# A change to a kernel

A Trainium2 kernel in Tile for eight cores. Each change is traced through the code before it is run; then its result is given, and at the end why.

## The inputs

From the reference program:

~~~python
kernel_name = 'mk_xattn_ffn_d1_seqx_r4_ccf8cf'
~~~

The reference program's inputs, by name, type and shape, before any split over the cores:

~~~text
x: bfloat16 [4, 512, 512]
ctx_1024: bfloat16 [4, 512, 256]
L0_xattn_in_proj_w: bfloat16 [512, 256]
L0_xattn_conv_w: bfloat16 [512, 4]
L0_xattn_conv_b: bfloat16 [512]
L0_xattn_x_proj_w: bfloat16 [48, 512]
L0_xattn_dt_proj_w: bfloat16 [512, 16]
L0_xattn_dt_proj_b: bfloat16 [512]
L0_xattn_A_log: bfloat16 [512, 16]
L0_xattn_D: bfloat16 [512]
L0_ffn_w_gate: bfloat16 [2048, 512]
L0_ffn_w_up: bfloat16 [2048, 512]
L0_ffn_w_down: bfloat16 [512, 2048]
~~~

## The kernel

This version passes the check below.

~~~python
import concourse.bass as bass
from concourse import mybir
F32 = mybir.dt.float32
BF = mybir.dt.bfloat16
AF = mybir.ActivationFunctionType
ALU = mybir.AluOpType
PSUM = bass.MemoryType.PSUM
P = 128
L = 512
NS = 16
CH = 128
NCH = L // CH
SEG = CH + 2
HN = 8
TOK = 64
EPS = 1e-5
GROUPS = [list(range(8))]
def input_shard_spec():
    bat = ("core_a", "core_b")
    all8 = ("core_a", "core_b", "hbm")
    return {
        "x": (bat, None, None),
        "ctx_1024": (bat, None, None),
        "L0_xattn_dt_proj_w": ("hbm", None),
        "L0_xattn_dt_proj_b": ("hbm",),
        "L0_xattn_A_log": ("hbm", None),
        "L0_xattn_D": ("hbm",),
        "L0_ffn_w_gate": (all8, None),
        "L0_ffn_w_up": (all8, None),
        "L0_ffn_w_down": (None, all8),
    }
def kernel(tc, ins, outs):
    nc = tc.nc
    V, S, G, T, SP = nc.vector, nc.scalar, nc.gpsimd, nc.tensor, nc.sync
    out = outs[0]
    from contextlib import ExitStack
    with ExitStack() as es:
        sb = es.enter_context(tc.tile_pool(name="sb", bufs=1))
        w1 = es.enter_context(tc.tile_pool(name="w1", bufs=2))
        pp = es.enter_context(tc.tile_pool(name="pp", bufs=3, space=PSUM))
        py = es.enter_context(tc.tile_pool(name="py", bufs=2, space=PSUM))
        pf = es.enter_context(tc.tile_pool(name="pf", bufs=1, space=PSUM))
        es.enter_context(tc.manual_schedule())
        pr_es = ExitStack()
        pr = pr_es.enter_context(tc.tile_pool(name="pr", bufs=1))
        def t(shape, dt, name):
            return sb.tile(shape, dt, name=name)
        def tp(shape, dt, name):
            return pr.tile(shape, dt, name=name)
        def flat(x):
            return x[:].rearrange("p a b -> p (a b)")
        wgT = t([P, 8, 4 * 256], BF, "wgT")
        wuT = t([P, 8, 4 * 256], BF, "wuT")
        wdT = t([P, 8, 2 * 512], BF, "wdT")
        wgs = t([P, 4, 256], BF, "wgs")
        wus = t([P, 4, 256], BF, "wus")
        wds = t([P, 2, 512], BF, "wds")
        xsend = [t([P, 8, 32], BF, f"xsend{c}") for c in range(NCH)]
        xrecv = [t([P, 8, 32], BF, f"xrecv{c}") for c in range(NCH)]
        osend = [t([P, 256], BF, f"osend{c}") for c in range(NCH - 1)] + [t([TOK, 512], BF, "osend_l")]
        orecv = [t([P, 8, 256], BF, f"orecv{c}") for c in range(NCH - 1)] + [t([TOK, 8, 512], BF, "orecv_l")]
        shared = [wgT[:], wuT[:], wdT[:]] + [a[:] for a in xrecv] + [a[:] for a in orecv]
        ctx_sb = tp([P, 4, 256], BF, "ctx_sb")
        W_sb = tp([P, 4, 256], BF, "W_sb")
        cw_sb = tp([P, 4, 4], BF, "cw_sb")
        cb_sb = tp([P, 4], BF, "cb_sb")
        xp_sb = tp([P, 512], BF, "xp_sb")
        dtw_sb = tp([P, 2, P], BF, "dtw_sb")
        al_sb = tp([P, 2, NS], BF, "al_sb")
        dtb_sb = tp([P, 2], BF, "dtb_sb")
        D_sb = tp([P, 2], BF, "D_sb")
        xz = tp([P, 2, L], BF, "xz")
        xc = t([P, 4, 256], BF, "xc")
        wg_sb = tp([P, 2, 512], BF, "wg_sb")
        wu_sb = tp([P, 2, 512], BF, "wu_sb")
        wd_sb = t([P, 4, 256], BF, "wd_sb")
        ctx_src = ins["ctx_1024"][0].rearrange("(lb p) d -> p lb d", p=P)
        ones = t([P, P], BF, "ones")
        onesd = t([P, P], BF, "onesd")
        ident = t([P, P], BF, "ident")
        V.memset(ones[:], 1.0)
        G.affine_select(
            out=ident[:], in_=ones[:], compare_op=ALU.is_equal, fill=0.0, base=0,
            pattern=[[-1, P]], channel_multiplier=1,
        )
        G.memset(xp_sb[:], 0.0)
        G.memset(dtw_sb[:], 0.0)
        S.preload_act_table_set("exp_and_others")
        SP.dma_start(out=W_sb[:], in_=ins["L0_xattn_in_proj_w"][:, :].rearrange("(et p) d -> p et d", p=P))
        SP.dma_start(out=cw_sb[:], in_=ins["L0_xattn_conv_w"][:, :].rearrange("(et p) k -> p et k", p=P))
        SP.dma_start(out=ctx_sb[:], in_=ctx_src)
        SP.dma_start(out=al_sb[:], in_=ins["L0_xattn_A_log"][:, :].rearrange("(et p) n -> p et n", p=P))
        SP.dma_start(out=wg_sb[:], in_=ins["L0_ffn_w_gate"][:, :].rearrange("(hb p) d -> p hb d", p=P))
        SP.dma_start(out=xp_sb[0:48, :], in_=ins["L0_xattn_x_proj_w"][:, :])
        SP.dma_start(out=cb_sb[:], in_=ins["L0_xattn_conv_b"][:].rearrange("(et p) -> p et", p=P))
        SP.dma_start(out=dtw_sb[:, :, 0:16], in_=ins["L0_xattn_dt_proj_w"][:, :].rearrange("(et p) r -> p et r", p=P))
        SP.dma_start(out=dtb_sb[:], in_=ins["L0_xattn_dt_proj_b"][:].rearrange("(et p) -> p et", p=P))
        hs = SP.snap(SP.partition_id() % 2)
        SP.dma_start(
            out=xz[:], in_=ins["x"][0][bass.ds(hs * 256, 256), :].rearrange("(et p) l -> p et l", p=P)
        )
        hv = V.snap(V.partition_id() % 2)
        SP.dma_start(out=wu_sb[:], in_=ins["L0_ffn_w_up"][:, :].rearrange("(hb p) d -> p hb d", p=P))
        SP.dma_start(out=wd_sb[:], in_=ins["L0_ffn_w_down"][:, :].rearrange("(db p) h -> p db h", p=P))
        SP.dma_start(out=D_sb[:], in_=ins["L0_xattn_D"][:].rearrange("(et p) -> p et", p=P))
        SP.dma_start(
            out=xc[:], in_=ins["x"][0][:, bass.ds(hs * 256, 256)].rearrange("(lb p) e -> p lb e", p=P)
        )
        nsem = 3 + 2 * NCH
        cc = es.enter_context(tc.collective(replica_groups=GROUPS, shared_outs=shared, sems=nsem))
        sems = list(cc.sems)
        def bcast(dst, src, sem, **kw):
            inc = cc.remote_dma_broadcast_einops(dst, src, remote_sem=sem, **kw)
            cc.wait_inc(sem, inc, acquire=[dst])
        V.memset(onesd[:], 1.0 / 512.0)
        epst = t([P, 1], F32, "epst")
        V.memset(epst[:], EPS)
        nonesd = t([P, P], BF, "nonesd")
        V.memset(nonesd[:], -1.0 / 512.0)
        xin = tp([P, 4, 3 + L], BF, "xin")
        V.memset(xin[:, :, 0:3], 0.0)
        NAB = 4
        abuf = [t([P, HN, SEG], F32, f"abuf{i}") for i in range(NAB)]
        bbuf = [t([P, HN, SEG], BF, f"bbuf{i}") for i in range(NAB)]
        for i in range(NAB):
            G.memset(abuf[i][:, :, 0:2], 0.0)
            G.memset(bbuf[i][:, :, 0:2], 0.0)
        mhalf = t([P, 2], F32, "mhalf")
        G.memset(mhalf[:], -0.5)
        nb = [0]
        slots = [(pp, "pro"), (pp, "pro"), (pp, "pro"), (py, "y"), (py, "y"), (pf, "g"), (pf, "u"), (pf, "o")]
        def bank(shape, dt):
            pool, tag = slots[nb[0] % 8]
            nb[0] += 1
            return pool.tile(shape, dt, name="bk_" + tag, tag=tag)
        def transposes(blocks, ncols=1024):
            ps = bank([P, ncols], BF)
            for i, blk in enumerate(blocks):
                T.transpose(ps[:, i * P:(i + 1) * P], blk, ident[:])
            return ps
        ctxT = tp([P, 2, L], BF, "ctxT")
        WT = tp([P, 2, 512], BF, "WT")
        diagw = tp([P, 4, 4, P], BF, "diagw")
        xpT = tp([P, 4, P], BF, "xpT")
        dtT = tp([P, 256], BF, "dtT")
        u = t([P, 4, L], BF, "u")
        xdbl = t([P, L], BF, "xdbl")
        delta = t([P, 2, L], F32, "delta")
        du = t([P, 2, L], BF, "du")
        uown = t([P, 2, L], BF, "uown")
        Bbc = t([P, NCH, NS, CH], BF, "Bbc")
        Cbc = t([P, NCH, NS, CH], BF, "Cbc")
        bc_dram = nc.dram_tensor("bc_dram", [NCH, 32, CH], BF)
        HL = 256
        wps = bank([P, P], F32)
        for i in range(26):
            T.matmul(wps[:], ones[:], ones[:], start=True, stop=True)
        for e2 in range(2):
            ps = transposes([W_sb[:, et, db * P:(db + 1) * P] for db in range(2) for et in (2 * e2, 2 * e2 + 1)], 512)
            dst, src = WT[:, :, e2 * 256:e2 * 256 + 256], ps[:].rearrange("p (a b) -> p a b", a=2)
            if e2 == 0:
                S.copy(dst, src)
            else:
                V.tensor_copy(dst, src)
        for lh in range(2):
            ps = transposes([ctx_sb[:, lb, db * P:(db + 1) * P] for db in range(2) for lb in range(2 * lh, 2 * lh + 2)], 512)
            dst, src = ctxT[:, :, lh * 256:lh * 256 + 256], ps[:].rearrange("p (a b) -> p a b", a=2)
            if lh == 1:
                S.copy(dst, src)
            else:
                V.tensor_copy(dst, src)
        def taps(eng, et):
            for k in range(4):
                eng.tensor_scalar(diagw[:, et, k, :], ident[:], cw_sb[:, et, k:k + 1], None, ALU.mult)
        taps(V, 0)
        taps(V, 1)
        taps(G, 3)
        aexp = t([P, 2, NS], F32, "aexp")
        Aneg = t([P, 2, NS], F32, "Aneg")
        S.activation(aexp[:], al_sb[:], AF.Exp)
        G.tensor_scalar(Aneg[:], aexp[:], -1.0, None, ALU.mult)
        def inproj(l0):
            for e2 in range(2):
                ps = bank([P, 2, HL], F32)
                for e in range(2):
                    et = 2 * e2 + e
                    for db in range(2):
                        T.matmul(ps[:, e, :], WT[:, db, et * P:(et + 1) * P], ctxT[:, db, l0:l0 + HL], start=db == 0, stop=db == 1)
                dst = xin[:, 2 * e2:2 * e2 + 2, 3 + l0:3 + l0 + HL]
                if e2 == 0:
                    S.copy(dst, ps[:])
                else:
                    V.tensor_copy(dst, ps[:])
        cb_f = t([P, 4], F32, "cb_f")
        def conv(l0, e2):
            ps = bank([P, 2, HL], F32)
            for e in range(2):
                et = 2 * e2 + e
                for k in range(4):
                    T.matmul(ps[:, e, :], diagw[:, et, k, :], xin[:, et, l0 + k:l0 + k + HL], start=k == 0, stop=k == 3)
            for e in range(2):
                et = 2 * e2 + e
                S.activation(u[:, et, l0:l0 + HL], ps[:, e, :], AF.Silu, bias=cb_f[:, et:et + 1])
        inproj(0)
        taps(V, 2)
        inproj(256)
        S.preload_act_table_set("silu_and_others")
        V.tensor_copy(cb_f[:], cb_sb[:])
        ps = transposes([wg_sb[:, hb, db * P:(db + 1) * P] for db in range(4) for hb in range(2)])
        V.tensor_copy(flat(wgs), ps[:])
        bcast(wgT[:], flat(wgs), sems[0], repeat="R p f -> S p R f")
        ps = transposes([xp_sb[:, et * P:(et + 1) * P] for et in range(4)], 512)
        V.tensor_copy(flat(xpT), ps[:])
        ps = transposes([dtw_sb[:, et, :] for et in range(2)], 256)
        V.tensor_copy(dtT[:], ps[:])
        st = t([P, 2, 6], F32, "st")
        mv = t([P, 2, 2], F32, "mv")
        for et in range(2):
            V.bn_stats(st[:, et, :], xz[:, et, :])
        for et in range(2):
            V.bn_aggr(mv[:, et, :], st[:, et, :])
        ve = t([P, 2], F32, "ve")
        rstd = t([P, 2], F32, "rstd")
        V.tensor_scalar(ve[:], mv[:, :, 1], EPS, None, ALU.add)
        G.tensor_tensor(rstd[:], ve[:], mhalf[:, 0:2], ALU.pow)
        zt = tp([P, 2, L], BF, "zt")
        sz = t([P, 2, L], BF, "sz")
        dtb_f = t([P, 2], F32, "dtb_f")
        V.tensor_copy(dtb_f[:], dtb_sb[:])
        conv(0, 0)
        conv(0, 1)
        conv(256, 0)
        def xproj(l0):
            ps = bank([P, HL], F32)
            for et in range(4):
                T.matmul(ps[:], xpT[:, et, :], u[:, et, l0:l0 + HL], start=et == 0, stop=et == 3)
            V.tensor_copy(xdbl[:, l0:l0 + HL], ps[:])
        def bounce(src, c0):
            SP.dma_start(
                out=bc_dram[c0:c0 + 2, :, :].rearrange("c n l -> n c l"), in_=src.rearrange("n (c l) -> n c l", c=2),
            )
        def dtproj(l0):
            ps = bank([P, 2, HL], F32)
            for et in range(2):
                T.matmul(ps[:, et, :], dtT[:, et * P:(et + 1) * P], xdbl[:, l0:l0 + HL], start=True, stop=True)
            return ps
        def softplus(ps, l0):
            for et in range(2):
                S.activation(delta[:, et, l0:l0 + HL], ps[:, et, :], AF.Softplus, bias=dtb_f[:, et:et + 1])
        def own(l0):
            V.tensor_copy(uown[:, :, l0:l0 + HL], u[:, bass.ds(hv * 2, 2), l0:l0 + HL])
        def mkdu(l0):
            V.tensor_tensor(du[:, :, l0:l0 + HL], delta[:, :, l0:l0 + HL], uown[:, :, l0:l0 + HL], ALU.mult)
        def load_bc(c, which):
            if which == 0:
                SP.dma_start(out=Bbc[:, c, :, :], in_=bc_dram[c, 0:16, :].partition_broadcast(P))
            else:
                SP.dma_start(out=Cbc[:, c, :, :], in_=bc_dram[c, 16:32, :].partition_broadcast(P))
        for et in range(2):
            V.tensor_scalar(zt[:, et, :], xz[:, et, :], mv[:, et, 0:1], rstd[:, et:et + 1], ALU.subtract, ALU.mult)
        xproj(0)
        bounce(xdbl[16:48, 0:256], 0)
        load_bc(0, 0)
        load_bc(0, 1)
        load_bc(1, 0)
        load_bc(1, 1)
        S.activation(flat(sz), flat(zt), AF.Silu)
        conv(256, 1)
        S.preload_act_table_set("softplus")
        pe0 = dtproj(0)
        xproj(256)
        pe1 = dtproj(256)
        softplus(pe0, 0)
        softplus(pe1, 256)
        S.preload_act_table_set("exp_and_others")
        own(0)
        own(256)
        mkdu(0)
        def exps(g):
            c, et, hf = g // 4, (g % 4) // 2, g % 2
            a = abuf[g % NAB]
            for n in range(HN):
                S.activation(
                    a[:, n, 2:], delta[:, et, c * CH:(c + 1) * CH], AF.Exp, scale=Aneg[:, et, hf * HN + n:hf * HN + n + 1]
                )
        def bmul(g):
            c, et, hf = g // 4, (g % 4) // 2, g % 2
            b = bbuf[g % NAB]
            dus = du[:, et, c * CH:(c + 1) * CH]
            V.tensor_tensor(
                b[:, :, 2:], dus.unsqueeze(1).to_broadcast([P, HN, CH]), Bbc[:, c, hf * HN:(hf + 1) * HN, :], ALU.mult,
            )
        exps(0)
        exps(1)
        ps = transposes([wu_sb[:, hb, db * P:(db + 1) * P] for db in range(4) for hb in range(2)])
        V.tensor_copy(flat(wus), ps[:])
        ps = transposes([wd_sb[:, db, hb * P:(hb + 1) * P] for hb in range(2) for db in range(4)])
        V.tensor_copy(flat(wds), ps[:])
        bcast(wuT[:], flat(wus), sems[1], repeat="R p f -> S p R f")
        bcast(wdT[:], flat(wds), sems[2], repeat="R p f -> S p R f")
        mkdu(256)
        bmul(0)
        bmul(1)
        xT = t([P, 2, L], BF, "xT")
        xd2 = t([P, HL], BF, "xd2")
        diagD = t([P, 2, P], BF, "diagD")
        wgv = wgT[:].rearrange("p r (d h) -> p r d h", d=4)
        wuv = wuT[:].rearrange("p r (d h) -> p r d h", d=4)
        wdv = wdT[:].rearrange("p r (h d) -> p r h d", h=2)
        def rest():
            ps = transposes([xc[:, lb, et * P:(et + 1) * P] for et in range(2) for lb in range(4)])
            V.tensor_copy(flat(xT), ps[:])
            for et in range(2):
                V.tensor_scalar(diagD[:, et, :], ident[:], D_sb[:, et:et + 1], None, ALU.mult)
            G.tensor_copy(xd2[:], xdbl[:, 256:512])
            bounce(xd2[16:48, :], 2)
            for c in (2, 3):
                load_bc(c, 0)
                load_bc(c, 1)
            yield
        pr_es.close()
        wk = es.enter_context(tc.tile_pool(name="wk", bufs=2, reuse_waits="tile"))
        def centred(r):
            def rt(i):
                return r[:].rearrange("p (b i) t -> p b i t", i=2).rearrange("p b h (e t) -> p b (h e) t", e=2)[:, :, i, :]
            xcp = pp.tile([P, 4, 4, 16], F32, name="xcp", tag="pro")
            T.matmul(xcp[:], ident[:], flat(r), start=True, stop=False)
            for j in range(4):
                T.matmul(xcp[:], nonesd[:], rt(j).unsqueeze(2).to_broadcast([P, 4, 4, 16]), start=False, stop=j == 3)
            return xcp
        def flat3(x):
            return x[:].rearrange("p a b c -> p (a b c)")
        def squares(xcp):
            sq = wk.tile([P, 4, TOK], BF, name="sq", tag="sq")
            S.activation(sq[:].rearrange("p d (b t) -> p b d t", b=4), xcp[:], AF.Square)
            xcn = wk.tile([P, 4, 4, 16], BF, name="xcn", tag="xcn")
            S.copy(flat3(xcn), flat3(xcp))
            return sq, xcn
        def proj(ps, wv, xn, blocks):
            for i, H in enumerate(blocks):
                for d in range(4):
                    T.matmul(ps[:, i, :], wv[:, H // 2, d, (H % 2) * P:(H % 2 + 1) * P], xn[:, :, d, :], start=d == 0, stop=d == 3)
        def down(o, gt, blocks, first, last):
            for i, H in enumerate(blocks):
                for d in range(4):
                    T.matmul(
                        o[:, :, d, :], wdv[:, H // 2, H % 2, d * P:(d + 1) * P], gt[:, i * TOK:(i + 1) * TOK],
                        start=False, stop=last and d == 3 and i == len(blocks) - 1,
                    )
        def residual(o, r):
            T.matmul(o[:], ident[:], flat(r), start=True, stop=False)
        def ffn(c):
            xcp = centred(xrecv[c])
            yield
            sq, xcn = squares(xcp)
            var = pp.tile([P, TOK], F32, name="var", tag="pro")
            for i in range(4):
                T.matmul(var[0:TOK, 0:1], sq[:, i, :], onesd[:, 0:1], start=i == 0, stop=i == 3)
            yield
            vee = wk.tile([TOK, 1], F32, name="vee", tag="vee")
            V.tensor_scalar(vee[:], var[0:TOK, 0:1], EPS, None, ALU.add)
            yield
            rs = wk.tile([TOK, 1], F32, name="rs", tag="rs")
            G.tensor_tensor(rs[:], vee[:], mhalf[0:TOK, 0:1], ALU.pow)
            dg = wk.tile([TOK, TOK], BF, name="dg", tag="dg")
            G.tensor_scalar(dg[:], ident[0:TOK, 0:TOK], rs[:, 0:1], None, ALU.mult)
            yield
            rb = pp.tile([P, TOK], F32, name="rb", tag="pro")
            T.matmul(rb[:], ones[0:TOK, :], dg[:], start=True, stop=True)
            xn = wk.tile([P, 4, 4, 16], BF, name="xn", tag="xn")
            V.tensor_tensor(xn[:], xcn[:], rb[:].rearrange("p (b t) -> p b t", b=4).unsqueeze(2).to_broadcast([P, 4, 4, 16]), ALU.mult)
            gts = []
            o = None
            for q in range(2):
                blocks = range(8 * q, 8 * q + 8)
                g = pf.tile([P, 8, TOK], F32, name="g", tag="g")
                proj(g, wgv, xn, blocks)
                yield
                up = pf.tile([P, 8, TOK], F32, name="up", tag="u")
                proj(up, wuv, xn, blocks)
                th = wk.tile([P, 8 * TOK], BF, name="fth", tag="fth")
                S.activation(th[:], flat(g), AF.Tanh, scale=0.5)
                yield
                uc = wk.tile([P, 8 * TOK], BF, name="uc", tag="uc")
                S.activation(uc[:], flat(up), AF.Copy, scale=0.5)
                sg = wk.tile([P, 8 * TOK], BF, name="sg", tag="sg")
                V.scalar_tensor_tensor(sg[:], th[:], 1.0, flat(g), ALU.add, ALU.mult)
                gt = wk.tile([P, 8 * TOK], BF, name="gated", tag="gated")
                G.tensor_tensor(gt[:], sg[:], uc[:], ALU.mult)
                gts.append(gt)
            o = pf.tile([P, 4, 4, 16], F32, name="o", tag="o")
            residual(o, xrecv[c])
            down(o, gts[0], range(8), True, False)
            yield
            down(o, gts[1], range(8, 16), False, True)
            yield
            x3 = wk.tile([P, 4, TOK], BF, name="x3", tag="x3")
            for h in range(2):
                S.copy(
                    x3[:, h::2, :].rearrange("p e (b t) -> p e b t", b=4), o[:, :, 2 * h:2 * h + 2, :].rearrange("p b e t -> p e b t"),
                )
            tr = pp.tile([P, 256], BF, name="tr", tag="pro")
            for q in range(2):
                T.transpose(tr[:, q * P:(q + 1) * P], x3[:, 2 * q:2 * q + 2, :].rearrange("p a k -> p (a k)"), ident[:])
            yield
            S.copy(osend[c][:], tr[:])
            bcast(orecv[c][:], osend[c][:], sems[3 + NCH + c], repeat="R p f -> S p R f")
            for k in range(2):
                for b in range(4):
                    SP.dma_start(
                        out=out[b, c * CH:(c + 1) * CH, :].rearrange("(R t) (k d) -> t R k d", t=16, k=2)[:, :, k, :],
                        in_=orecv[c][k * 64 + b * 16:k * 64 + b * 16 + 16, :, :],
                    )
        def ffn_last(c):
            S.preload_act_table_set("natural_log_exp_and_others")
            xcp = centred(xrecv[c])
            yield
            sq, xcn = squares(xcp)
            var = pp.tile([P, TOK], F32, name="var", tag="pro")
            for i in range(4):
                T.matmul(var[:], onesd[:], sq[:, i, :], start=i == 0, stop=i == 3)
            lv = wk.tile([P, TOK], F32, name="lv", tag="lv", bufs=1)
            S.activation(lv[:], var[:], AF.Ln, bias=epst[:, 0:1])
            rs = wk.tile([P, TOK], F32, name="rsl", tag="rsl", bufs=1)
            S.activation(rs[:], lv[:], AF.Exp, scale=-0.5)
            S.preload_act_table_set("silu_and_others")
            xn = wk.tile([P, 4, 4, 16], BF, name="xn", tag="xn")
            V.tensor_tensor(xn[:], xcn[:], rs[:].rearrange("p (b t) -> p b t", b=4).unsqueeze(2).to_broadcast([P, 4, 4, 16]), ALU.mult)
            yield
            o = pf.tile([P, 4, 4, 16], F32, name="o", tag="o")
            residual(o, xrecv[c])
            gts = []
            for q in range(4):
                blocks = range(4 * q, 4 * q + 4)
                g = pf.tile([P, 4, TOK], F32, name="g", tag="g") if q % 2 == 0 else py.tile([P, 4, TOK], F32, name="gy", tag="y")
                proj(g, wgv, xn, blocks)
                up = pf.tile([P, 4, TOK], F32, name="up", tag="u") if q % 2 == 0 else py.tile([P, 4, TOK], F32, name="uy", tag="y")
                proj(up, wuv, xn, blocks)
                sg = wk.tile([P, 4 * TOK], BF, name="sgl", tag="sgl")
                S.activation(sg[:], flat(g), AF.Silu)
                gt = wk.tile([P, 4 * TOK], BF, name="gtl", tag="gtl", bufs=4)
                V.tensor_tensor(gt[:], sg[:], flat(up), ALU.mult)
                gts.append(gt)
                if q >= 1:
                    down(o, gts[q - 1], range(4 * q - 4, 4 * q), q == 1, False)
            down(o, gts[3], range(12, 16), False, True)
            x3 = wk.tile([P, 4, TOK], BF, name="x3", tag="x3")
            xv = x3[:].rearrange("p d (b t) -> p d b t", b=4)
            ov = o[:].rearrange("p b d t -> p d b t")
            S.copy(xv[:, 0:2], ov[:, 0:2])
            V.tensor_copy(xv[:, 2:4], ov[:, 2:4])
            tr = pp.tile([P, 512], BF, name="tr", tag="pro")
            for d in range(4):
                T.transpose(tr[0:TOK, d * P:(d + 1) * P], x3[:, d, :], ident[:])
            S.copy(osend[c][:, 0:256], tr[0:TOK, 0:256])
            V.tensor_copy(osend[c][:, 256:512], tr[0:TOK, 256:512])
            bcast(orecv[c][:], osend[c][:], sems[3 + NCH + c], repeat="R p f -> S p R f")
            for b in range(4):
                eng = S if b % 2 else SP
                eng.dma_start(
                    out=out[b, c * CH:(c + 1) * CH, :].rearrange("(R t) d -> t R d", t=16),
                    in_=orecv[c][b * 16:b * 16 + 16, :, :],
                )
            yield
        NB = NCH * 4
        live = [rest()]
        def step(n=1):
            for gen in list(live):
                for _ in range(n):
                    if next(gen, "end") == "end":
                        live.remove(gen)
                        break
        hcs = {}
        ys = {}
        def scan(g):
            c, et, hf = g // 4, (g % 4) // 2, g % 2
            a, b = abuf[g % NAB], bbuf[g % NAB]
            h = wk.tile([P, HN, SEG], BF, name="h", tag="h", bufs=4)
            V.tensor_tensor_scan(
                h[:].rearrange("p n s -> p (n s)"), a[:].rearrange("p n s -> p (n s)"),
                b[:].rearrange("p n s -> p (n s)"), 0.0, ALU.mult, ALU.add,
            )
            hc = wk.tile([P, HN, CH], BF, name="hc", tag="hc", bufs=3)
            eng = V if g % 4 == 3 else G
            eng.tensor_tensor(hc[:], h[:, :, 2:], Cbc[:, c, hf * HN:(hf + 1) * HN, :], ALU.mult)
            hcs[g] = hc
            if c < NCH - 1:
                G.tensor_copy(b[:, :, 1], h[:, :, SEG - 1])
        def accum(g):
            c, et, hf = g // 4, (g % 4) // 2, g % 2
            l0, l1 = c * CH, (c + 1) * CH
            if hf == 0:
                ys[g // 2] = py.tile([P, CH], F32, name="y", tag="y")
            y = ys[g // 2]
            if hf == 0:
                T.matmul(y[:], diagD[:, et, :], uown[:, et, l0:l1], start=True, stop=False)
            hc = hcs.pop(g)
            for n in range(HN):
                T.matmul(y[:], ident[:], hc[:, n, :], start=False, stop=(hf == 1 and n == HN - 1))
        def gate(g):
            c, et, hf = g // 4, (g % 4) // 2, g % 2
            l0, l1 = c * CH, (c + 1) * CH
            y = ys.pop(g // 2)
            gt = wk.tile([P, CH], BF, name="gt", tag="gt")
            V.tensor_tensor(gt[:], y[:], sz[:, et, l0:l1], ALU.mult)
            V.tensor_tensor(
                xsend[c][:].rearrange("p s (e t) -> p s e t", e=2)[:, :, et, :],
                gt[:].rearrange("p (s t) -> p s t", s=8),
                xT[:, et, l0:l1].rearrange("p (s t) -> p s t", s=8), ALU.add,
            )
            if et == 1:
                bcast(xrecv[c][:], xsend[c][:], sems[3 + c], rearrange="R p S f -> S p R f")
                if c < NCH - 1:
                    start[g + 2] = ffn(c)
        start = {}
        for g in range(NB):
            if g + 2 < NB:
                exps(g + 2)
            step()
            scan(g)
            if g in start:
                live.append(start.pop(g))
            step()
            if g >= 1:
                accum(g - 1)
            if g % 4 == 3:
                gate(g - 2)
            if g % 4 == 0 and g > 0:
                gate(g - 1)
            if g + 2 < NB:
                bmul(g + 2)
        accum(NB - 1)
        gate(NB - 1)
        f2, f3 = live[-1], ffn_last(NCH - 1)
        while len(live) > 1:
            step()
        next(f2)
        next(f2)
        next(f2)
        next(f2, None)
        next(f3)
        next(f2, None)
        next(f3)
        for _ in f2:
            pass
        for _ in f3:
            pass
~~~

## The check

Each version is built for the chip and then run in the instruction-level simulator with its race detector on. The run must end, and the outputs must be finite and agree with the reference within bounds. A version can fail by a data race, a semaphore race, a deadlock, NaN or inf, wrong values, a read of memory that it has not written, or a refusal by the build. The simulator fills memory that was never written with NaN and refuses most reads of bytes that still belong to an earlier tile. Tile gives a tile its slot at its first write; tiles of one tag take their slots in the order in which the code first writes them, while other ready work may be reordered; a deadlock over slots is found when the kernel is built.

## Change 1, to the kernel above

~~~diff
--- before.py
+++ after.py
@@ -37,7 +37,7 @@
     with ExitStack() as es:
         sb = es.enter_context(tc.tile_pool(name="sb", bufs=1))
         w1 = es.enter_context(tc.tile_pool(name="w1", bufs=2))
-        pp = es.enter_context(tc.tile_pool(name="pp", bufs=3, space=PSUM))
+        pp = es.enter_context(tc.tile_pool(name="pp", bufs=2, space=PSUM))
         py = es.enter_context(tc.tile_pool(name="py", bufs=2, space=PSUM))
         pf = es.enter_context(tc.tile_pool(name="pf", bufs=1, space=PSUM))
         es.enter_context(tc.manual_schedule())
@@ -128,11 +128,11 @@
         mhalf = t([P, 2], F32, "mhalf")
         G.memset(mhalf[:], -0.5)
         nb = [0]
-        slots = [(pp, "pro"), (pp, "pro"), (pp, "pro"), (py, "y"), (py, "y"), (pf, "g"), (pf, "u"), (pf, "o")]
+        slots = [(pp, "pro"), (pp, "pro"), (py, "y"), (py, "y"), (pf, "g"), (pf, "g"), (pf, "u"), (pf, "o")]
         def bank(shape, dt):
             pool, tag = slots[nb[0] % 8]
             nb[0] += 1
-            return pool.tile(shape, dt, name="bk_" + tag, tag=tag)
+            return pool.tile(shape, dt, name="bk_" + tag, tag=tag, bufs=2 if tag == "g" else None)
         def transposes(blocks, ncols=1024):
             ps = bank([P, ncols], BF)
             for i, blk in enumerate(blocks):
@@ -302,7 +302,7 @@
         bmul(0)
         bmul(1)
         xT = t([P, 2, L], BF, "xT")
-        xd2 = t([P, HL], BF, "xd2")
+        xd2 = t([P, 2, CH], BF, "xd2")
         diagD = t([P, 2, P], BF, "diagD")
         wgv = wgT[:].rearrange("p r (d h) -> p r d h", d=4)
         wuv = wuT[:].rearrange("p r (d h) -> p r d h", d=4)
@@ -312,12 +312,11 @@
             V.tensor_copy(flat(xT), ps[:])
             for et in range(2):
                 V.tensor_scalar(diagD[:, et, :], ident[:], D_sb[:, et:et + 1], None, ALU.mult)
-            G.tensor_copy(xd2[:], xdbl[:, 256:512])
-            bounce(xd2[16:48, :], 2)
-            for c in (2, 3):
-                load_bc(c, 0)
-                load_bc(c, 1)
-            yield
+        def late_bc(c):
+            G.tensor_copy(xd2[:, c % 2, :], xdbl[:, c * CH:(c + 1) * CH])
+            SP.dma_start(out=bc_dram[c, :, :], in_=xd2[16:48, c % 2, :])
+            load_bc(c, 0)
+            load_bc(c, 1)
         pr_es.close()
         wk = es.enter_context(tc.tile_pool(name="wk", bufs=2, reuse_waits="tile"))
         def centred(r):
@@ -349,17 +348,19 @@
                     )
         def residual(o, r):
             T.matmul(o[:], ident[:], flat(r), start=True, stop=False)
+        def gbuf():
+            return pf.tile([P, 8, TOK], F32, name="g", tag="g", bufs=2)
         def ffn(c):
             xcp = centred(xrecv[c])
             yield
             sq, xcn = squares(xcp)
+            yield
             var = pp.tile([P, TOK], F32, name="var", tag="pro")
             for i in range(4):
                 T.matmul(var[0:TOK, 0:1], sq[:, i, :], onesd[:, 0:1], start=i == 0, stop=i == 3)
             yield
             vee = wk.tile([TOK, 1], F32, name="vee", tag="vee")
             V.tensor_scalar(vee[:], var[0:TOK, 0:1], EPS, None, ALU.add)
-            yield
             rs = wk.tile([TOK, 1], F32, name="rs", tag="rs")
             G.tensor_tensor(rs[:], vee[:], mhalf[0:TOK, 0:1], ALU.pow)
             dg = wk.tile([TOK, TOK], BF, name="dg", tag="dg")
@@ -369,30 +370,45 @@
             T.matmul(rb[:], ones[0:TOK, :], dg[:], start=True, stop=True)
             xn = wk.tile([P, 4, 4, 16], BF, name="xn", tag="xn")
             V.tensor_tensor(xn[:], xcn[:], rb[:].rearrange("p (b t) -> p b t", b=4).unsqueeze(2).to_broadcast([P, 4, 4, 16]), ALU.mult)
-            gts = []
-            o = None
-            for q in range(2):
-                blocks = range(8 * q, 8 * q + 8)
-                g = pf.tile([P, 8, TOK], F32, name="g", tag="g")
-                proj(g, wgv, xn, blocks)
-                yield
-                up = pf.tile([P, 8, TOK], F32, name="up", tag="u")
-                proj(up, wuv, xn, blocks)
+            g0 = gbuf()
+            proj(g0, wgv, xn, range(8))
+            u0 = pf.tile([P, 8, TOK], F32, name="up", tag="u")
+            proj(u0, wuv, xn, range(8))
+            yield
+            g1 = gbuf()
+            proj(g1, wgv, xn, range(8, 16))
+            yield
+            def act(g, up):
                 th = wk.tile([P, 8 * TOK], BF, name="fth", tag="fth")
                 S.activation(th[:], flat(g), AF.Tanh, scale=0.5)
-                yield
                 uc = wk.tile([P, 8 * TOK], BF, name="uc", tag="uc")
                 S.activation(uc[:], flat(up), AF.Copy, scale=0.5)
+                return th, uc
+            def silu(th, g):
                 sg = wk.tile([P, 8 * TOK], BF, name="sg", tag="sg")
                 V.scalar_tensor_tensor(sg[:], th[:], 1.0, flat(g), ALU.add, ALU.mult)
+                return sg
+            def mul(sg, uc):
                 gt = wk.tile([P, 8 * TOK], BF, name="gated", tag="gated")
                 G.tensor_tensor(gt[:], sg[:], uc[:], ALU.mult)
-                gts.append(gt)
+                return gt
+            th0, uc0 = act(g0, u0)
+            yield
+            sg0 = silu(th0, g0)
+            u1 = pf.tile([P, 8, TOK], F32, name="up", tag="u")
+            proj(u1, wuv, xn, range(8, 16))
+            yield
+            gt0 = mul(sg0, uc0)
+            th1, uc1 = act(g1, u1)
+            yield
+            sg1 = silu(th1, g1)
             o = pf.tile([P, 4, 4, 16], F32, name="o", tag="o")
             residual(o, xrecv[c])
-            down(o, gts[0], range(8), True, False)
-            yield
-            down(o, gts[1], range(8, 16), False, True)
+            down(o, gt0, range(8), True, False)
+            yield
+            gt1 = mul(sg1, uc1)
+            yield
+            down(o, gt1, range(8, 16), False, True)
             yield
             x3 = wk.tile([P, 4, TOK], BF, name="x3", tag="x3")
             for h in range(2):
@@ -411,6 +427,8 @@
                         out=out[b, c * CH:(c + 1) * CH, :].rearrange("(R t) (k d) -> t R k d", t=16, k=2)[:, :, k, :],
                         in_=orecv[c][k * 64 + b * 16:k * 64 + b * 16 + 16, :, :],
                     )
+            yield
+        STAGES = ["5B", "6A", "6B", "7A", "7B", "8B", "9A", "9B", "10A", "10B", "11A", "11B", "12B", "13A"]
         def ffn_last(c):
             S.preload_act_table_set("natural_log_exp_and_others")
             xcp = centred(xrecv[c])
@@ -432,7 +450,7 @@
             gts = []
             for q in range(4):
                 blocks = range(4 * q, 4 * q + 4)
-                g = pf.tile([P, 4, TOK], F32, name="g", tag="g") if q % 2 == 0 else py.tile([P, 4, TOK], F32, name="gy", tag="y")
+                g = pf.tile([P, 4, TOK], F32, name="g", tag="g", bufs=2) if q % 2 == 0 else py.tile([P, 4, TOK], F32, name="gy", tag="y")
                 proj(g, wgv, xn, blocks)
                 up = pf.tile([P, 4, TOK], F32, name="up", tag="u") if q % 2 == 0 else py.tile([P, 4, TOK], F32, name="uy", tag="y")
                 proj(up, wuv, xn, blocks)
@@ -463,13 +481,20 @@
                 )
             yield
         NB = NCH * 4
-        live = [rest()]
-        def step(n=1):
-            for gen in list(live):
-                for _ in range(n):
-                    if next(gen, "end") == "end":
-                        live.remove(gen)
-                        break
+        plan = {"0A": [iter([rest()])], "1A": [], "4B": [], "6B": []}
+        plan = {}
+        def at(stage, fn):
+            plan.setdefault(stage, []).append(fn)
+        at("0B", rest)
+        at("1A", lambda: late_bc(2))
+        at("6A", lambda: late_bc(3))
+        ffns = [ffn(c) for c in range(NCH - 1)]
+        for c in range(NCH - 1):
+            for stage in STAGES:
+                at(f"{int(stage[:-1]) + 4 * c}{stage[-1]}", lambda c=c: next(ffns[c]))
+        def run(stage):
+            for fn in plan.pop(stage, []):
+                fn()
         hcs = {}
         ys = {}
         def scan(g):
@@ -481,7 +506,7 @@
                 b[:].rearrange("p n s -> p (n s)"), 0.0, ALU.mult, ALU.add,
             )
             hc = wk.tile([P, HN, CH], BF, name="hc", tag="hc", bufs=3)
-            eng = V if g % 4 == 3 else G
+            eng = V if g == NB - 1 else G
             eng.tensor_tensor(hc[:], h[:, :, 2:], Cbc[:, c, hf * HN:(hf + 1) * HN, :], ALU.mult)
             hcs[g] = hc
             if c < NCH - 1:
@@ -510,38 +535,29 @@
             )
             if et == 1:
                 bcast(xrecv[c][:], xsend[c][:], sems[3 + c], rearrange="R p S f -> S p R f")
-                if c < NCH - 1:
-                    start[g + 2] = ffn(c)
-        start = {}
         for g in range(NB):
+            run(f"{g}A")
             if g + 2 < NB:
                 exps(g + 2)
-            step()
             scan(g)
-            if g in start:
-                live.append(start.pop(g))
-            step()
             if g >= 1:
                 accum(g - 1)
-            if g % 4 == 3:
-                gate(g - 2)
-            if g % 4 == 0 and g > 0:
-                gate(g - 1)
+                if g % 2 == 0:
+                    gate(g - 1)
+            run(f"{g}B")
             if g + 2 < NB:
                 bmul(g + 2)
         accum(NB - 1)
         gate(NB - 1)
-        f2, f3 = live[-1], ffn_last(NCH - 1)
-        while len(live) > 1:
-            step()
-        next(f2)
-        next(f2)
-        next(f2)
-        next(f2, None)
+        f3 = ffn_last(NCH - 1)
+        for stage in ("16A", "16B", "17A", "17B", "18A"):
+            run(stage)
         next(f3)
-        next(f2, None)
+        run("18B")
+        run("19A")
         next(f3)
-        for _ in f2:
-            pass
+        for stage in ("19B", "20B", "21A"):
+            run(stage)
         for _ in f3:
             pass
+        assert not plan, plan
~~~

### Trace

1. Hunks in order.
 - `pp` goes from 3 buffers to 2. `slots` becomes two "pro", two "y", two "g", "u", "o", and `bank` passes `bufs=2` for "g".
 - `xd2` becomes `[P, 2, CH]`, still 512 bytes per partition.
 - `rest` loses its bounce, its loads and its `yield`; `late_bc(c)` is new.
 - `gbuf()` is new, and `ffn` is recut into segments.
 - `STAGES` is new, and `ffn_last` takes "g" with `bufs=2`.
 - `live`/`step` give way to `plan`, `at` and `run`.
 - The `hc` multiply goes to VectorE only for g = 15.
 - The main loop gates at even g; the tail runs stages 16A to 21A and asserts that `plan` is empty.

2. PSUM space. Tags are pro 2, y 2, g 2, u 1 and o 1, which makes 8 banks. The Trainium skill's PSUM page gives 8 banks of 2 KiB per partition. `[P, 8, TOK]` F32 is 2048 bytes and `[P, 1024]` BF is 2048 bytes, so each tile fits one bank. Every "g" call passes `bufs=2`: `bank`, `gbuf` and `ffn_last`.

3. Prologue rotation with two "pro" slots. Counting `bank` calls from 0: conv(256,1) is 16 (pro), `pe0` is 17 (pro), xproj(256) is 18 (y), `pe1` is 19 (y), wu is 20 and wd is 21 (g, g). Only `pe0` is held across other `bank` calls. `softplus(pe0, 0)` and `softplus(pe1, 256)` free `pe0` and `pe1` before either tag is requested again.

4. Does `rest` still behave as a generator? It has no `yield` left. `plan = {"0A": [iter([rest()])], ...}` therefore executes its body while the dictionary is built, and `at("0B", rest)` executes it again at g = 0. The body writes `xT` and `diagD` from `xc`, `ident` and `D_sb`; both runs write the same values. The calls are bank numbers 22 (u) and 23 (o), each released by its `V.tensor_copy`. The first `plan` is discarded, so its iterator is never called. The duplication costs work and does not alter values. `diagD` is first read by `accum(0)` at g = 1 and `xT` by `gate(1)` at g = 2, both after 0B.

5. The second run reads `D_sb`, a `pr` tile, after `pr_es.close()`. Formerly that read preceded the first `wk` tile. Now `scan(0)` has already written one `h` and one `hc`. Can those bytes be D_sb's?
 - By tile() order, ctx 2048, W 2048, cw 32, cb 32, xp 1024, dtw 512, al 64 and dtb 32 (padded) put `D_sb` at offset 5792 of `pr`.
 - If `wk` starts at the same base, `h` has four slots of 2080 bytes, from 0 to 8320, and `hc` starts at 8320. Offset 5792 is in the third `h` slot, first used by `scan(2)`.
 - By first-write order in `pr`, `D_sb` is near 11936. The first `hc` would end at 10368.
 - With tiles packed as first written, `h` and `hc` end at 4128, below both offsets.

 Under each layout the first `h` and `hc` miss `D_sb`. The pool has `reuse_waits="tile"`, which reads as waits per overlapped tile. A pool-wide wait would instead close a cycle: `h` would wait for a release that needs a later read. The printed lines do not show the allocator, so a residual doubt stays here.

6. `late_bc(2)` at 1A: `xd2[:, 0, :]` takes `xdbl[:, 256:384]`, then rows 16:48 (32 partitions by 128) go to `bc_dram[2]`, whose shape is 32 by 128. `load_bc` reads the same slice afterwards. `bmul(8)`, the first reader of `Bbc[:, 2]`, runs at g = 6. `late_bc(3)` at 6A uses `xd2[:, 1, :]` and columns 384:512; its first reader is `bmul(12)` at g = 10. `Cbc` is needed later still, by `scan(8)` and `scan(12)`. `xproj(256)` wrote all partitions of those columns. The two calls share no half of `xd2`.

7. Stage count against yields. `ffn` now yields after centred, squares, var, dg, g0/u0, g1, act0, sg0/u1, gt0/act1, sg1/first down, gt1, second down, tr, and the output DMAs: 14. `STAGES` has 14 entries, so no `next` raises StopIteration. c = 0 covers 5B..13A, c = 1 covers 9B..17A and c = 2 covers 13B..21A.

8. Tail coverage. The loop consumes up to 15B. The remaining keys are 16B, 17A, 17B, 18A, 18B, 19A, 19B, 20B and 21A. All are named in the tail and 16A is merely empty, so `assert not plan` holds.

9. PSUM lifetimes in `ffn(0)`.
 - g0: 7B to `silu` at 9B. g1: 8B to 10B.
 - u0: 7B to 9A. u1: 9B to 10A.
 - o: 10B to 12B.
 - `ffn(1)` asks for g0 and u0 at 11B, and for its o at 14B, all after release.
 - "pro": xcp 5B–6A, var 6B–7A, rb inside 7B, tr 12B–13A. The next xcp is at 9B, the next rb inside 11B and the third xcp at 13B. At most two are live.

 One slot for "u" is enough because `act(g0, u0)` is emitted before the `u1` projection.

10. `wk` pairs. th0 is written at 9A, th1 at 10A. `mul(sg0, uc0)` precedes `act(g1, u1)`. gt0 spans 10A–10B and gt1 spans 11A–11B. xcn lives 6A–7B, xn 7B–9B. No third tile of a tag is written before the first one's last reader is emitted.

11. Engines. `G.tensor_tensor(gt...)` takes SBUF `sg` and `uc`; `uc` was copied out of PSUM by ScalarE. `silu` reads th from SBUF and g from PSUM, a single PSUM tensor, as the skill's PSUM page requires of VectorE. GpSimd now multiplies `h` by `Cbc` for g = 3, 7 and 11 too, all SBUF operands.

12. Gating. At even g, `accum(g-1)` completes `y` with n = 7, then `gate(g-1)` pops key (g-1)//2. g = 2 handles chunk 0 et 0, and g = 4 handles et 1 and broadcasts `xrecv[0]`. `ffn(0)` first reads it at 5B. The middle trip g = 8 broadcasts chunk 1, read at 9B; g = 12 broadcasts chunk 2, read at 13B. The final `gate(15)` precedes `ffn_last`. Each broadcast keeps its own semaphore and destination, and all cores emit the same order.

13. Tail PSUM and tables. Act1 of `ffn(2)` (Tanh) is at 18A, before `ffn_last` preloads its logarithm set. Between there and the silu preload, `ffn(2)` emits no ScalarE function. Later it emits only copies, which the skill's ScalarE page puts in every set. "pro" sees xcp and var of the last chunk, both read before tr at 20B. The last `o` is asked for after x3 of `ffn(2)` reads the earlier one. The `gy`/`uy` tiles follow `gate(15)`'s last `y`.

14. Weighing. Bank totals, stage counts, slot lifetimes and late loads close. The double execution of `rest` is harmless in value. The riskiest access is the `D_sb` read at 0B, after `wk` has begun over `pr`; the computed offsets and `reuse_waits="tile"` close it as far as printed. If that fails, a build-time slot cycle is the likeliest form. The forecast is a pass.

Verdict before the run: it passes the check (chance of passing: 72 in 100).

### Result

The version deadlocked.

~~~text
concourse.bass_interp.DeadlockException: Deadlock detected!
Core 0, ins I-475, BassTilePoolBoundary (release boundary of pool pr) from kernel.py::320 deadlocked waiting for instruction I-514, InstTensorScalarPtr from kernel.py::314 to complete in instruction I-475
Core 0, ins I-475, BassTilePoolBoundary (release boundary of pool pr) from kernel.py::320 deadlocked waiting for instruction I-515, InstTensorScalarPtr from kernel.py::314 to complete in instruction I-475
Core 0, ins I-475, BassTilePoolBoundary (release boundary of pool pr) from kernel.py::320 deadlocked waiting for instruction I-1951, BassTileRelease from test.py::544 to start in instruction I-475
Core 0, ins I-476, BassTilePoolBoundary (alloc boundary of pool wk) from kernel.py::321 deadlocked waiting for instruction I-475, BassTilePoolBoundary (release boundary of pool pr) from kernel.py::320 to start in instruction I-476
Core 0, ins I-500, InstTensorScalarPtr from kernel.py::504 deadlocked waiting for instruction I-476, BassTilePoolBoundary (alloc boundary of pool wk) from kernel.py::321 to complete in instruction I-500
Core 0, ins I-502, InstTensorTensor from kernel.py::510 deadlocked waiting for instruction I-476, BassTilePoolBoundary (alloc boundary of pool wk) from kernel.py::321 to complete in instruction I-502
Core 0, ins I-502, InstTensorTensor from kernel.py::510 deadlocked waiting for instruction I-500, InstTensorScalarPtr from kernel.py::504 to complete in instruction I-502
Core 0, ins I-503, InstTensorCopy from kernel.py::513 deadlocked waiting for instruction I-476, BassTilePoolBoundary (alloc boundary of pool wk) from kernel.py::321 to complete in instruction I-503
Core 0, ins I-503, InstTensorCopy from kernels/tile_own_
~~~

## Trying a fix

The `pr` release boundary I-475 (`kernel.py::320`) waits for I-514 and I-515 (`::314`) and for I-1951, likely `D_sb`'s tile release. Line 314 is the `diagD` multiply in `rest`. The `wk` boundary I-476 (`::321`) waits for I-475, and I-500 and I-502, the scan and multiply of `scan(0)`, wait for I-476. Under `manual_schedule` VectorE reaches I-514 only after I-500, so the cycle closes. `at("0B", rest)` put the read there; step 5 dismissed this pool-wide wait. The message is cut after I-503. Every `pr` read must precede the first `wk` write. Hoisting the `diagD` loop above `pr_es.close()` supplies that and keeps the transposes at 0B. The discarded first `plan`, whose `rest()` runs the body an extra time, goes too. No other deferred body reads `pr`.

~~~diff
--- before.py
+++ after.py
@@ -311,6 +311,4 @@
             ps = transposes([xc[:, lb, et * P:(et + 1) * P] for et in range(2) for lb in range(4)])
             V.tensor_copy(flat(xT), ps[:])
-            for et in range(2):
-                V.tensor_scalar(diagD[:, et, :], ident[:], D_sb[:, et:et + 1], None, ALU.mult)
         def late_bc(c):
             G.tensor_copy(xd2[:, c % 2, :], xdbl[:, c * CH:(c + 1) * CH])
@@ -318,4 +316,6 @@
             load_bc(c, 0)
             load_bc(c, 1)
+        for et in range(2):
+            V.tensor_scalar(diagD[:, et, :], ident[:], D_sb[:, et:et + 1], None, ALU.mult)
         pr_es.close()
         wk = es.enter_context(tc.tile_pool(name="wk", bufs=2, reuse_waits="tile"))
@@ -482,5 +482,4 @@
             yield
         NB = NCH * 4
-        plan = {"0A": [iter([rest()])], "1A": [], "4B": [], "6B": []}
         plan = {}
         def at(stage, fn):
~~~

Both `D_sb` reads now precede `pr_es.close()` and `scan(0)`, so I-475's counterpart waits only on earlier work. `diagD` lives in `sb`, so its size and place do not change. `rest` runs once, using bank 22 ("u"), and `xT` is ready before `gate(1)` at g = 2. Fourteen segments match fourteen stages and PSUM stays at 8 banks. The remaining risk is a second fault in the recut `ffn` or its tail, hidden by this deadlock. Chance of passing: 88 in 100.

The patched version passed the check.

The run confirms that this deadlock is gone and no second fault shows in the check; the patched version was not run on a chip. The patch cures the fault for the check. It gives up only the place of the two `diagD` multiplies after `scan(0)`; the transposes stay at 0B. `at("0A", rest)` would also put the reads ahead of the scan, but no run tested it. No run tested the removal of the first `plan` alone.

## Why change 1 failed

The deciding rule is read from the message: the handover from `pr` to `wk` is one boundary for the whole pool. It waits for every late accessor of the old pool before any tile of the new pool is written, and `reuse_waits="tile"` does not lift that here.

Before the change, `live = [rest()]` and the `step()` before `scan(g)` put the reads ahead of the first `wk` write.

On a chip. The build stops while the instructions are being ordered, so no program exists and nothing reaches a chip.

The trace in hindsight. Step 5 went wrong. It found the right read and named the right cycle: "A pool-wide wait would instead close a cycle". It then leaned on the assumption that `reuse_waits="tile"` means waits per overlapped tile, and spent its work on byte offsets. The sum 5792 for `D_sb` recounts correctly, but an address does not help when the handover is one boundary for the whole pool.

The printed order was enough to rank the danger first: `pr_es.close()`, then the `wk` pool, then `scan(0)` writing `h`, then `run(f"{g}B")` reading `D_sb`, with scan and read both on VectorE under `manual_schedule`. Step 14 said the offsets and `reuse_waits="tile"` close the doubt "as far as printed", although step 5 had left it open.

Step 4 is right that running `rest` twice costs work and does not change values. The run at 0B is the blocked one, and by the rule above it would be blocked without the extra run too. The remaining counts, 14 stages and 8 banks among them, recount correctly.

To carry over. When a change moves an access of a closed pool's tile behind the first write into the pool that takes over its space, on the same in-order engine or through a chain of waits, treat the pool boundary as waiting for that access whatever the byte offsets say. List every tile of the closed pool that the moved code still touches.
